# A change to a kernel

A Trainium2 kernel in raw Bass. Each change is traced through the code before it is run; then its result is given, and at the end why.

## The inputs

From the reference program:

~~~python
kernel_name = 'mk_gnn_resnorm_d1_gnn_r32_1c1727'
_drawn_inputs = setup_inputs
def setup_inputs(seed: int=0):
    np.random.seed(seed)
    _w = jnp.asarray
    def _rec_inputs():
        import jax
        import jax.numpy as jnp
        _gk = jax.random.key(seed)
        x = -0.001812 + 1 * jax.random.normal(jax.random.fold_in(_gk, 1), (3125, 32), jnp.float32)
        _s = jax.random.randint(jax.random.fold_in(_gk, 2), (25000,), 0, 3125, jnp.int32)
        _d = jax.random.randint(jax.random.fold_in(_gk, 3), (25000,), 0, 3125, jnp.int32)
        _loop = jnp.arange(3125, dtype=jnp.int32)
        src = jnp.concatenate([_s, _d, _loop])
        dst = jnp.concatenate([_d, _s, _loop])
        _o = jnp.argsort(dst, stable=True)
        src = src[_o]
        dst = dst[_o]
        edge_attr_10 = jax.random.uniform(jax.random.fold_in(_gk, 12), (53125, 10), jnp.float32, 0.0, 0.999998)
        edge_attr_3 = 0.00158508 + 0.999651 * jax.random.normal(jax.random.fold_in(_gk, 13), (53125, 3), jnp.float32)
        edge_weight = jax.random.uniform(jax.random.fold_in(_gk, 14), (53125,), jnp.float32, 0.0, 0.999997)
        return (x, src, dst, edge_attr_10, edge_attr_3, edge_weight)
    x, src, dst, edge_attr_10, edge_attr_3, edge_weight = _rec_inputs()
    def _L0_gnn_setup():
        import jax, jax.numpy as jnp
        import numpy as np
        SQRT3 = 3.0 ** 0.5
        def _mlp(emb, w1, w2):
            h = jax.nn.relu(emb @ w1 / jnp.sqrt(jnp.float32(w1.shape[0])))
            return h @ w2 / jnp.sqrt(jnp.float32(w2.shape[0]))
        key = jax.random.key(seed)
        ks = jax.random.split(key, 10)
        N, E = (10000, 5000)
        x = jax.random.normal(ks[0], (N, 32), jnp.float32)
        edge_src = jax.random.randint(ks[1], (E,), 0, N)
        edge_dst = jax.random.randint(ks[2], (E,), 0, N)
        edge_vec = jax.random.normal(ks[3], (E, 3), jnp.float32)
        emb = jax.random.uniform(ks[4], (E, 10), jnp.float32)
        norm = jax.random.uniform(ks[5], (E,), jnp.float32)
        fc1_w1 = jax.random.normal(ks[6], (10, 16), jnp.float32)
        fc1_w2 = jax.random.normal(ks[7], (16, 512), jnp.float32)
        fc2_w1 = jax.random.normal(ks[8], (10, 16), jnp.float32)
        fc2_w2 = jax.random.normal(ks[9], (16, 384), jnp.float32)
        return dict(x=x, edge_src=edge_src, edge_dst=edge_dst, edge_vec=edge_vec, emb=emb, norm=norm, num_nodes=N, fc1_w1=fc1_w1, fc1_w2=fc1_w2, fc2_w1=fc2_w1, fc2_w2=fc2_w2)
    _L0_gnn_all = _L0_gnn_setup()
    _L0_gnn_in = {k: v for k, v in _L0_gnn_all.items() if k in ('fc1_w1', 'fc1_w2', 'fc2_w1', 'fc2_w2')}
    del _L0_gnn_all
    return {'x': x, 'src': src, 'dst': dst, 'edge_attr_10': edge_attr_10, 'edge_attr_3': edge_attr_3, 'edge_weight': edge_weight, 'L0_gnn_fc1_w1': _L0_gnn_in['fc1_w1'], 'L0_gnn_fc1_w2': _L0_gnn_in['fc1_w2'], 'L0_gnn_fc2_w1': _L0_gnn_in['fc2_w1'], 'L0_gnn_fc2_w2': _L0_gnn_in['fc2_w2']}
def setup_inputs(seed=0):
    import zlib
    import numpy as np
    out = dict(_drawn_inputs(seed))
    spreads = {}
    factors = {}
    for name, (base, spread) in spreads.items():
        noise = np.random.default_rng([zlib.crc32(name.encode()), seed]).standard_normal(out[name].shape)
        drawn = base * np.exp(spread * noise) if base else spread * noise
        out[name] = jnp.asarray(drawn.astype(out[name].dtype))
    for name, factor in factors.items():
        out[name] = (out[name] * factor).astype(out[name].dtype)
    return out
~~~

## The kernel

This version passes the check below. Parts that the changes do not touch are left out, as marked.

~~~python
import math
from contextlib import ExitStack
import concourse.bass as bass
from concourse import mybir
F32 = mybir.dt.float32
BF16 = mybir.dt.bfloat16
I32 = mybir.dt.int32
ALU = mybir.AluOpType
ACT = mybir.ActivationFunctionType
AX = mybir.AxisListType
N = 3125
E = 53125
D = 32
TE = 128
T = 4
BE = TE * T
NB = -(-E // BE)
EP = NB * BE
TILES = NB * T
WIN = 42
PARTS = 3
OH = 10
P = 125
NT = N // P
OC = 40
HID = 10
SB = 12
SUPERS = -(-NB // SB)
CHUNK = 32 * NT
CA = 16
TA = CA * T
HALVES = ((0, 13), (13, NT))
SQRT3 = math.sqrt(3.0)
EPS = 1e-5
def program(nc, xp, xt, src_t, dst_t, base_t, bases_row, emb, vec_t, wgt, w1, w2a, w2b, out):
    ctx = ExitStack()
    with ctx:
        def sb(name, shape, dt=F32):
            return ctx.enter_context(nc.sbuf_tensor(name, shape, dt))
        def sem(name):
            return ctx.enter_context(nc.semaphore(name))
# ... lines 42 to 46 left out
        iota_i = sb("iota_i", [128, P], I32)
        iota = sb("iota", [128, P])
        rank_i = sb("rank_i", [128, WIN], I32)
        rank = sb("rank", [128, WIN], BF16)
        strip_sum = sb("strip_sum", [128, D])
# ... lines 52 to 55 left out
        sum_m = sb("sum_m", [128, 4, 8])
        rep_m = sb("rep_m", [128, 4, 16, 8], BF16)
        less = [sb(f"less{n}", [128, 128], BF16) for n in range(2)]
# ... lines 59 to 65 stand in the diff
        base_i = sb("base_i", [128, NB], I32)
        base_f = sb("base_f", [128, NB])
        bases = sb("bases", [1, NB], I32)
        place = sb("place", [128, TILES], BF16)
        wgt_s = sb("wgt_s", [128, TILES])
        r4 = sb("r4", [128, TILES, 4])
# ... lines 72 to 78 stand in the diff
        oht_r = [sb(f"oht{n}", [WIN, BE], BF16) for n in range(2)]
        emb_r = [sb(f"emb{n}", [96, BE], BF16) for n in range(3)]
        e_in = sb("e_in", [SB * HID, BE])
        e_rest = sb("e_rest", [SB * HID, BE])
        e_part = sb("e_part", [SB * HID, PARTS, BE], BF16)
# ... lines 84 to 87 left out
        h2_r = [sb(f"h2_{n}", [128, BE]) for n in range(3)]
        p_s = sb("p_s", [128, 4, BE])
        z_s = sb("z_s", [128, 4, BE])
# ... lines 91 to 97 stand in the diff
        ohs_r = [sb(f"ohs{n}", [128, T, WIN]) for n in range(2)]
        acc = sb("acc", [128, 4 * CHUNK])
        eo_all = sb("eo_all", [128, NB, T, OC])
        late = eo_all[:].rearrange("p b t c -> p (b t c)")
        at = [20 * T * OC]
        def early(rows, size):
            first = at[0]
            at[0] += size
            assert at[0] <= NB * T * OC
# ... lines 107 to 113 stand in the diff
        inv_t = early(128, TILES)
        tmp_t = early(128, TILES)
        place_f = early(128, TILES)
        bad = early(128, TILES)
        w1_s = early(96, 2 * 128).rearrange("p (n c) -> p n c", n=2)
        w1_mid = early(96, 128).bitcast(BF16).rearrange("p (n c) -> p n c", n=2)
        w2a_s = early(128, 2 * 128).rearrange("p (n c) -> p n c", n=2)
        xd = sb("xd", [128, T, D])
        dst_w = sb("dst_w", [128, T])
        eo_s = z_s[:, 0, 0:T * D].rearrange("p (t d) -> p t d", t=T)
        oh_w = z_s[:, 1:3, :].rearrange("p a e -> p (a e)")[:, 0:T * P].rearrange("p (t m) -> p t m", t=T)
        centre = sb("centre", [128, D])
        xt_n = sb("xt_n", [128, CHUNK])
        yn = sb("yn", [128, NT, D])
        sq = sb("sq", [128, NT, D])
        st = sb("st", [128, 6, NT])
        ps = ctx.enter_context(nc.psum_tensor("ps", [128, 8, 512], F32))
        f_ps = ps[:, 4, :]
        s2_ps = ps[:, 5, :]
        h1_ps = ps[:, 5, :]
        rows_ps = ps[:, 4, 0:T * D].rearrange("p (t d) -> p t d", t=T)
        h2_ps = ps[:, 6, :]
        v_ps = ps[:, 7, :]
        node_ps = ps[:, 6, 0:WIN]
        oht_ps = ps[0:WIN, 6, :].bitcast(BF16)[:, 0:BE]
        turned_ps = ps[:, 7, :]
        last_ps = ps[:, 0, :]
# ... lines 141 to 146 left out
        wgt_loaded = sem("wgt_loaded")
# ... lines 148 to 155 left out
        misfit_sum = sem("misfit_sum")
        misfits_ready = sem("misfits_ready")
# ... lines 158 to 161 left out
        x_part_ready = sem("x_part_ready")
        x_rest_ready = sem("x_rest_ready")
        x_stored = sem("x_stored")
# ... lines 165 to 200 left out
        fin_step = sem("fin_step")
        gsc_done = sem("gsc_done")
        tanh_done = sem("tanh_done")
        vec_step = sem("vec_step")
        e_free = sem("e_free")
        weighed = sem("weighed")
# ... lines 207 to 209 left out
        acc_done = sem("acc_done")
# ... lines 211 to 220 left out
        std_ready = sem("std_ready")
        y_ready = sem("y_ready")
        stored = sem("stored")
        block = ctx.enter_context(nc.Block())
        def real(m):
            return 0 <= m < NB
        STEPS = range(-5, NB + 6)
        @block.sync
        def _(sp):
            def load_window(m):
# ... lines 231 to 237 stand in the diff
                if m >= 3:
                    sp.wait_ge(h2_done, m - 2)
                for first in (0, 32, 64):
                    sp.dma_start(emb_r[m % 3][first:first + PARTS * HID], e_dram[:, m * HID:m * HID + HID, :]
                                 ).then_inc(emb_loaded[m % 3], 16)
            def load_super(q):
                rows = min(SB, NB - SB * q) * HID
                if q >= 1:
                    sp.wait_ge(e_part_ready, PARTS * q)
                sp.dma_start(e_in[0:rows], emb[SB * HID * q:SB * HID * q + rows, :]).then_inc(e_loaded, 16)
            def store_super(q):
                rows = min(SB, NB - SB * q) * HID
                sp.wait_ge(e_part_ready, PARTS * (q + 1))
                sp.dma_start(e_dram[:, SB * HID * q:SB * HID * q + rows, :].rearrange("n r e -> r n e"), e_part[0:rows]
                             ).then_inc(e_stored, 16)
            sp.dma_start(src_i[:, 0:TA], src_t[:, 0:TA]).then_inc(src_loaded, 16)
            sp.dma_start(xt_s, xp.rearrange("(p m) c -> p m c", p=P)).then_inc(xt_loaded, 16)
            load_super(0)
            sp.dma_start(bases[:], bases_row).then_inc(bases_loaded, 16)
            sp.dma_start(w1_s, w1).then_inc(weights_loaded, 16)
# ... lines 258 to 269 stand in the diff
            load_window(2)
            load_emb(1)
            load_window(3)
            sp.dma_start(vt[:, TA:TILES, :], vec_t[:, TA:TILES, :]).then_inc(vect_loaded, 16)
            sp.dma_start(src_i[:, TA:TILES], src_t[:, TA:TILES]).then_inc(src_loaded, 16)
            load_emb(2)
            sp.dma_start(wgt_s[:], wgt).then_inc(wgt_loaded, 16)
            for i in STEPS:
                if i == 3:
                    sp.dma_start(xt_n[:], xt).then_inc(nodes_loaded, 16)
# ... lines 280 to 287 left out
            sp.wait_ge(y_ready, 1)
            first, end = HALVES[0]
            sp.dma_start(out.rearrange("(p m) d -> p m d", p=P)[:, first:end, :], yn[0:P, first:end, :]).then_inc(stored, 16)
            sp.wait_ge(stored, 32)
        @block.gpsimd
        def _(pool):
            def gather(m, first, end):
                n = m % 4
                if first == 0 and m >= 4:
                    pool.wait_ge(fe_copied, m - 3)
                if first == 0 and m == CA:
                    pool.wait_ge(src_loaded, 32)
                for t in range(first, end):
                    nc.gpsimd.indirect_dma_start(
                        xs_r[n][:, t, :], None, xp, bass.IndirectOffsetOnAxis(src_i[:, m * T + t:m * T + t + 1], axis=0)
                    ).then_inc(gathered[n], 16)
            def rows_at_destinations(m):
                if m >= 1:
                    pool.wait_ge(rows_final, m)
                for t in range(T):
                    nc.gpsimd.indirect_dma_start(
                        xd[:, t, :], None, xp, bass.IndirectOffsetOnAxis(dst_i[:, m * T + t:m * T + t + 1], axis=0)
# ... lines 310 to 314 left out
            def rest_of_emb(q, n):
                rows = min(SB, NB - SB * q) * HID
                pool.wait_ge(e_part_ready, PARTS * q + n + 1)
                if n == 0:
                    nc.gpsimd.tensor_tensor(e_rest[0:rows], e_in[0:rows], e_part[0:rows, 0, :], ALU.subtract
                                            ).then_inc(e_rest_ready, 1)
                else:
                    nc.gpsimd.tensor_tensor(e_part[0:rows, 2, :], e_rest[0:rows], e_part[0:rows, 1, :], ALU.subtract
# ... lines 323 to 328 left out
            def directions(m):
                fe = fe_r[m % 2]
                r = r4[:, T * m:T * m + T, 1:4].unsqueeze(3).to_broadcast([128, T, 3, 16])
# ... lines 332 to 336 left out
                if m == CA:
                    pool.wait_ge(r4_ready, 2)
# ... lines 339 to 344 stand in the diff
            nc.gpsimd.iota(iota_i[:], pattern=[[1, P]], base=0, channel_multiplier=0).then_inc(pool_consts, 1)
            nc.gpsimd.iota(rank_i[:], pattern=[[1, WIN]], base=0, channel_multiplier=0).then_inc(pool_consts, 1)
            pool.wait_ge(pool_consts, 4)
            nc.gpsimd.affine_select(out=ident[:], in_=ident[:], compare_op=ALU.not_equal, fill=1.0, base=0,
# ... lines 349 to 352 left out
            gather(0, 0, 2)
            rest_of_emb(0, 0)
# ... lines 355 to 372 stand in the diff
            with pool.Else():
# ... lines 374 to 383 stand in the diff
                            gather(3, 2, T)
                        if i >= -1:
                            gather(i + 5, 0, T)
                    else:
                        if real(i + 5):
# ... lines 389 to 394 stand in the diff
        @block.scalar
        def _(act):
            def tanhs(k):
                act.wait_ge(gsc_done, k + 1)
                nc.scalar.activation(eo_all[:, k, :, 0:16], gsc[:], ACT.Tanh).then_inc(tanh_done, 1)
            def copy_oht(m):
# ... lines 401 to 403 left out
                nc.scalar.copy(oht_r[m % 2][:], oht_ps).then_inc(oht_copied, 1)
            def copy_f(m):
# ... lines 406 to 408 left out
                nc.scalar.copy(f_r[m % 2][:], f_ps).then_inc(f_copied, 1)
            def copy_u(k):
# ... lines 411 to 413 left out
                nc.scalar.copy(u_r[k % 2][:], s2_ps).then_inc(u_ready, 1)
            def copy_sources(m):
# ... lines 416 to 418 left out
                nc.scalar.copy(fe_r[m % 2][:, :, :, 0:8], xs_r[m % 4][:].rearrange("p t (g u) -> p t g u", u=8)
                               ).then_inc(fe_copied, 1)
            def copy_rows(m):
# ... lines 422 to 424 left out
                nc.scalar.copy(fe_r[m % 2][:, :, :, 8:16], rows_ps.rearrange("p t (g u) -> p t g u", u=8)
                               ).then_inc(rows_copied, 1)
            def copy_one_hot(k):
                act.wait_ge(oh_made, k + 1)
                if k >= 2:
                    act.wait_ge(node_done, k - 1)
                nc.scalar.copy(ohs_r[k % 2][:], oh_r[k % OH][:]).then_inc(ohs_ready, 1)
            def part_of_v(m, n):
                act.wait_ge(s1_step, 3 * m + n + 1)
                nc.scalar.copy(v_s[:], v_ps).then_inc(v_step, 1)
# ... lines 435 to 439 left out
            def hidden_2(m):
                act.wait_ge(h2_done, m + 1)
                if m >= 3:
                    act.wait_ge(z_done, m - 2)
                nc.scalar.activation(h2_r[m % 3][:], h2_ps, ACT.Relu, scale=1.0 / math.sqrt(10.0)).then_inc(h2_ready, 1)
            def part_of_emb(q, n):
                rows = min(SB, NB - SB * q) * HID
# ... lines 447 to 452 left out
                nc.scalar.copy(e_part[0:rows, n, :], (e_in if n == 0 else e_rest)[0:rows]).then_inc(e_part_ready, 1)
# ... lines 454 to 465 left out
            for n in range(PARTS):
                if n == 0:
# ... lines 468 to 474 stand in the diff
            act.dma_start(e_dram[:, 0:SB * HID, :].rearrange("n r e -> r n e"), e_part[0:SB * HID]).then_inc(e_stored, 16)
            copy_oht(0)
            act.wait_ge(emb_zeroed, 1)
            act.wait_ge(e_stored, 16)
# ... lines 479 to 484 stand in the diff
                    hidden_1(i + 1)
                if real(i):
# ... lines 487 to 497 left out
                if real(i - 3):
                    tanhs(i - 3)
                if real(i - 1):
                    copy_u(i - 1)
                if real(i + 2):
# ... lines 503 to 510 stand in the diff
                    nc.scalar.activation(nrm_t[:, TA:TILES], n2_t[:, TA:TILES], ACT.Sqrt).then_inc(norm_ready, 1)
            nc.scalar.activation(warmed[:], warm[:], ACT.Sqrt)
            for n, (first, end) in enumerate(HALVES):
                act.wait_ge(nodes_turned, n + 1)
                nc.scalar.activation(sq[:, first:end, :], yn[:, first:end, :], ACT.Square).then_inc(squared, 1)
            act.wait_ge(var_ready, 1)
            nc.scalar.activation(st[:, 2, :], st[:, 1, :], ACT.Sqrt).then_inc(std_ready, 1)
            first, end = HALVES[1]
            act.wait_ge(y_ready, 2)
            act.dma_start(out.rearrange("(p m) d -> p m d", p=P)[:, first:end, :], yn[0:P, first:end, :]).then_inc(stored, 16)
        @block.vector
        def _(dve):
# ... lines 523 to 527 left out
            def one_hot(m):
                nc.vector.tensor_tensor(oh_r[m % OH][:], rank[:].unsqueeze(1).to_broadcast([128, T, WIN]),
                                        place[:, T * m:T * m + T].unsqueeze(2).to_broadcast([128, T, WIN]),
# ... lines 531 to 537 stand in the diff
                    dve.wait_ge(vect_loaded, 16 if first == 0 else 32)
                    return nc.vector.tensor_tensor(r4[:, part, 1:4], vt[:, part], vt[:, part], ALU.mult)
                if step == 1:
                    return nc.vector.tensor_reduce(n2_t[:, part], r4[:, part, 1:4], AX.X, ALU.add)
# ... lines 542 to 544 left out
                if step == 3:
                    return nc.vector.tensor_tensor(tmp_t[:, part], n2_t[:, part], inv_t[:, part], ALU.mult)
                if step == 4:
                    return nc.vector.tensor_tensor(tmp_t[:, part], tmp_t[:, part], inv_t[:, part], ALU.mult)
                if step == 5:
                    return nc.vector.tensor_scalar(tmp_t[:, part], tmp_t[:, part], -0.5, 1.5, ALU.mult, ALU.add)
                if step == 6:
                    return nc.vector.tensor_tensor(inv_t[:, part], inv_t[:, part], tmp_t[:, part], ALU.mult)
                return nc.vector.tensor_tensor(r4[:, part, 1:4], vt[:, part],
                                               inv_t[:, part].unsqueeze(2).to_broadcast([128, end - first, 3]), ALU.mult)
            nc.vector.memset(warm[:], 1.0).then_inc(warm_set, 1)
            nc.vector.memset(r4[:, :, 0:1], 1.0).then_inc(setup_step, 1)
# ... lines 557 to 570 left out
            dve.wait_ge(x_rest_ready, 1)
            rest_of_x(1)
            link(nc.vector.tensor_tensor(place_f.rearrange("p (b t) -> p b t", t=T), dst_f[:].rearrange("p (b t) -> p b t", t=T),
                                         base_f[:].unsqueeze(2).to_broadcast([128, NB, T]), ALU.subtract))
# ... lines 575 to 579 left out
            link(nc.vector.tensor_scalar(bad, place_f, float(WIN), None, ALU.is_ge))
            link(nc.vector.scalar_tensor_tensor(out=bad, in0=place_f, scalar=0.0, in1=bad, op0=ALU.is_lt, op1=ALU.add))
            nc.vector.tensor_reduce(ext[:], bad, AX.X, ALU.add).then_inc(misfit_parts, 1)
# ... lines 583 to 588 stand in the diff
            nc.vector.tensor_tensor(w_first[64:96], w1_s[64:96], w1_mid[64:96], ALU.subtract).then_inc(weights_ready, 1)
# ... lines 590 to 597 stand in the diff
            nc.vector.tensor_copy(sum_m[:, 0:3, :], sel_w[:].unsqueeze(1).to_broadcast([128, 3, 8])).then_inc(consts_ready, 1)
            link(nc.vector.tensor_reduce(of_group[:], ident[:].rearrange("p (g c) -> p g c", g=4), AX.X, ALU.add))
            link(nc.vector.tensor_reduce(of_part[:], ident[:].rearrange("p (g n c) -> p n g c", g=4, n=4), AX.XY, ALU.add))
            nc.vector.tensor_scalar(less[1][:], ident[:], of_part[:, 2:3], -1.0, ALU.mult, ALU.mult).then_inc(rep_step, 1)
            link(nc.vector.tensor_tensor(of_part[:, 0:1], of_part[:, 0:1], of_part[:, 1:2], ALU.add))
            link(nc.vector.tensor_tensor(of_part[:, 1:2], of_part[:, 1:2], of_part[:, 2:3], ALU.add))
            link(nc.vector.tensor_tensor(of_part[:, 0:1], of_part[:, 0:1], of_part[:, 2:3], ALU.add))
            nc.vector.tensor_scalar(less[0][:], ident[:], of_part[:, 1:2], -1.0, ALU.mult, ALU.mult).then_inc(rep_step, 1)
            for g in range(4):
                link(nc.vector.tensor_scalar(sel_g[:, g, :], sel_w[:], of_group[:, g:g + 1], of_part[:, 0:1], ALU.mult, ALU.mult))
                nc.vector.tensor_copy(rep_m[:, g], sel_g[:, g, :].unsqueeze(1).to_broadcast([128, 16, 8])).then_inc(rep_step, 1)
            def late_constants():
                link(nc.vector.tensor_scalar(w_z[:], w_z[:], c2, None, ALU.mult))
                nc.vector.tensor_scalar(w_z[:, 0, 16:24], w_z[:, 0, 16:24], SQRT3, None, ALU.mult).then_inc(weights_ready, 1)
                nc.vector.tensor_copy(iota[:], iota_i[:]).then_inc(consts_ready, 1)
                link(nc.vector.tensor_reduce(strip_sum[:], ident[:].rearrange("p (g c) -> p c g", g=4), AX.X, ALU.add))
                nc.vector.tensor_scalar(centre[:], strip_sum[:], -1.0 / D, None, ALU.add).then_inc(consts_ready, 1)
            def products(m):
                dve.wait_ge(g_done, m + 1)
                dve.wait_ge(h1_ready, m + 1)
                nc.vector.tensor_tensor(p_s[:], ps[:, 0:4, :], h1_r[m % 2][:].unsqueeze(1).to_broadcast([128, 4, BE]),
                                        ALU.mult).then_inc(p_done, 1)
            def base_of(k):
                if k == 0:
                    dve.wait_ge(bases_loaded, 16)
                return dve.value_load(bases[0:1, k:k + 1], min_val=0, max_val=N - 1)
            def accumulate(k, base):
                dve.wait_ge(node_done, k + 1)
                if k == 0:
# ... lines 627 to 639 stand in the diff
                                        eo_all[:, k, :, 0:8].unsqueeze(2).to_broadcast([128, T, 3, 8]),
                                        ALU.mult).then_inc(eo_done, 1)
            def sum_along(m):
                dve.wait_ge(directed, m + 1)
                nc.vector.tensor_reduce(fe_r[m % 2][:, :, 0, 16:32], along_r[m % 2][:].rearrange("p t k u -> p t u k"), AX.X, ALU.add
                                        ).then_inc(along_done, 1)
            def products2(k):
                dve.wait_ge(rep_done, k + 1)
                dve.wait_ge(h2_ready, k + 1)
                nc.vector.tensor_tensor(z_s[:], ps[:, 0:4, :], h2_r[k % 3][:].unsqueeze(1).to_broadcast([128, 4, BE]),
                                        ALU.mult).then_inc(z_done, 1)
            def gates(k):
                dve.wait_ge(tr_done, k + 1)
                if k == 0:
                    dve.wait_ge(r4_ready, 1)
# ... lines 655 to 672 stand in the diff
                if real(i):
                    products(i)
                if real(i - 3):
                    gates(i - 3)
                if real(i - 1):
# ... lines 678 to 685 stand in the diff
                    gate_sums(i - 3)
                if real(i - 4):
                    outputs(i - 4)
# ... lines 689 to 694 left out
                for step, at_step in enumerate((0, 1, 3, 4, 5, 6, 7, 8)):
                    if i == at_step:
# ... lines 697 to 699 left out
                        if step == 1:
                            ins.then_inc(n2_ready, 1)
                        elif step == 7:
                            ins.then_inc(r4_ready, 1)
                        else:
                            ins.then_inc(r4_step, 1)
            with dve.If(flag):
                dve.wait_ge(acc_done, NB)
                nc.vector.memset(acc[:], 0.0).then_inc(fb_step, 1)
                dve.wait_ge(fb_step, 1)
                with dve.Fori(0, NB) as i:
                    nc.vector.tensor_copy(dst_w[:], dst_f[:, bass.ds(i * T, T)]).then_inc(fb_step, 1)
                    nc.vector.tensor_copy(eo_s, eo_all[:, bass.ds(i, 1), :, 8:OC].rearrange("p b t d -> p (b t) d")
                                          ).then_inc(fb_step, 1)
                    dve.wait_ge(fb_step, i * (2 + 2 * NT) + 3)
                    dve.sem_inc(fb_turn, 1)
                    with dve.Fori(0, NT) as m:
                        nc.vector.tensor_tensor(oh_w, iota[:].unsqueeze(1).to_broadcast([128, T, P]),
                                                dst_w[:].unsqueeze(2).to_broadcast([128, T, P]), ALU.is_equal).then_inc(fb_oh, 1)
                        dve.wait_ge(fb_oh, i * NT + m + 1)
                        nc.vector.tensor_scalar(dst_w[:], dst_w[:], -float(P), None, ALU.add).then_inc(fb_step, 1)
                        dve.wait_ge(fb_mm, i * NT + m + 1)
                        nodes = acc[0:D, bass.ds(m * P, P)]
                        nc.vector.tensor_tensor(nodes, nodes, ps[0:D, 0, 0:P], ALU.add).then_inc(fb_step, 1)
                        dve.wait_ge(fb_step, i * (2 + 2 * NT) + m * 2 + 5)
                nc.vector.engine_nop().then_inc(sums_ready, 1)
            with dve.Else():
                dve.wait_ge(acc_done, NB)
# ... lines 728 to 734 left out
            for first, end in HALVES:
                nc.vector.transpose(yn[:, first:end, :].rearrange("p m d -> p (m d)"),
                                    ps[:, 2:4, 0:CHUNK // 2].rearrange("p h (q m) -> p m h q", m=NT)[:, first:end]
# ... lines 738 to 746 left out
            nc.vector.tensor_scalar(st[:, 1, :], st[:, 5, :], 1.0 / D, EPS, ALU.mult, ALU.add).then_inc(var_ready, 1)
# ... lines 748 to 753 left out
            for first, end in HALVES:
                nc.vector.tensor_tensor(yn[:, first:end, :], yn[:, first:end, :],
                                        st[:, 3, first:end].unsqueeze(2).to_broadcast([128, end - first, D]),
                                        ALU.mult).then_inc(y_ready, 1)
        @block.tensor
        def _(pe):
            def turn_one_hot(m):
                pe.wait_ge(oh_made, m + 1)
                if m >= 1:
                    pe.wait_ge(oht_copied, m)
                if m >= 4:
                    pe.wait_ge(h2_ready, m - 3)
                if m >= 9:
                    pe.wait_ge(acc_done, m - 8)
                for t in range(T):
                    last = nc.tensor.transpose(oht_ps[:, TE * t:TE * t + TE], oh_r[m % OH][:, t, :], ident_h[:])
                last.then_inc(oht_turned, 1)
            def turn_features(m):
                pe.wait_ge(along_done, m + 1)
                pe.wait_ge(rows_copied, min(m + 2, NB))
# ... lines 774 to 777 left out
            def sum_1(m):
# ... lines 779 to 782 left out
                if m >= 3:
                    pe.wait_ge(e_free, m - 2)
# ... lines 785 to 791 left out
            def sum_2(k):
# ... lines 793 to 796 left out
                pe.wait_ge(h1_ready, min(k + 3, NB))
                for g in range(4):
                    last = nc.tensor.matmul(s2_ps[32 * g:32 * g + 32], w_z[:, min(g, 1), :], z_s[:, g, :],
                                            start=True, stop=True)
                last.then_inc(s2_done, 1)
            def over_nodes(k):
                pe.wait_ge(eo_done, k + 1)
                if k + 6 > NB:
                    pe.wait_ge(ohs_ready, k + 1)
                pe.wait_ge(h2_ready, min(k + 6, NB))
                for t in range(T):
                    last = nc.tensor.matmul(node_ps[32 * t:32 * t + 32], eo_all[:, k, t, 8:OC], ohs_r[k % 2][:, t, :],
                                            start=True, stop=True)
                last.then_inc(node_done, 1)
            def repeat(k):
                pe.wait_ge(p_done, min(k + 2, NB))
                pe.wait_ge(v_step, 3 * k + 3)
                for g in range(4):
                    last = nc.tensor.matmul(ps[:, g, :], rep_m[32 * g:32 * g + 32, g].rearrange("p j c -> p (j c)"), v_s[32 * g:32 * g + 32],
                                            start=True, stop=True)
                last.then_inc(rep_done, 1)
            def rows(m):
# ... lines 819 to 824 left out
                for t in range(T):
                    for n in range(PARTS):
                        last = nc.tensor.matmul(rows_ps[:, t, :], oht_r[m % 2][:, TE * t:TE * t + TE],
                                                window_r[m % 3][:, n, :], start=(n == 0), stop=(n == PARTS - 1))
                last.then_inc(rows_done, 1)
            def turn(k):
                pe.wait_ge(u_ready, k + 1)
                bank = 0 if k == NB - 1 else 7
                if k < NB - 1:
                    pe.wait_ge(v_step, 3 * min(k + 3, NB))
                if 1 <= k < NB - 1:
                    pe.wait_ge(e_free, k)
                for t in range(T):
                    last = nc.tensor.transpose(ps[:, bank, TE * t:TE * t + TE], u_r[k % 2][:, TE * t:TE * t + TE], ident[:])
                last.then_inc(tr_done, 1)
# ... lines 840 to 844 left out
            def hidden_2(m):
                pe.wait_ge(oht_copied, min(m + 4, NB))
                if m + 3 >= NB:
                    pe.wait_ge(acc_done, m - 5)
                nc.tensor.matmul(h2_ps, w_first[:, 1, :], emb_r[m % 3][:], start=True, stop=True).then_inc(h2_done, 1)
            def first_layer(m):
# ... lines 851 to 853 left out
                for g in range(4):
                    last = nc.tensor.matmul(ps[:, g, :], w_f[32 * g:32 * g + 32], f_r[m % 2][32 * g:32 * g + 32],
                                            start=True, stop=True)
                last.then_inc(g_done, 1)
            def misfits_of_all():
                pe.wait_ge(pool_consts, 5)
                pe.wait_ge(misfit_parts, 1)
                nc.tensor.matmul(ps[0:1, 7, 0:1], ext[:], ones[:], start=True, stop=True).then_inc(misfit_sum, 1)
            def keep_warm(n):
                for _ in range(n):
                    nc.tensor.matmul(ps[:, 1, 0:128], ident[:], ident[:], start=True, stop=True)
            def nodes_themselves():
                pe.wait_ge(nodes_loaded, 16)
                for h in range(2):
                    for g in range(4):
# ... lines 869 to 876 stand in the diff
                    over_nodes(i - 5)
                if real(i + 3):
# ... lines 879 to 886 stand in the diff
                    pe.wait_ge(misfits_ready, 1)
                if real(i + 1):
                    hidden_1(i + 1)
                if real(i):
# ... lines 891 to 897 stand in the diff
                if real(i - 1):
                    sum_2(i - 1)
                if real(i - 2):
# ... lines 901 to 908 stand in the diff
                    keep_warm(4)
                if i in (NB + 1, NB + 2):
                    keep_warm(8)
                if i == NB + 3:
                    keep_warm(4)
            with pe.If(flag):
                with pe.Fori(0, NB) as i:
                    with pe.Fori(0, NT) as m:
                        pe.wait_ge(fb_oh, i * NT + m + 1)
                        for t in range(T):
                            last = nc.tensor.matmul(ps[0:D, 0, 0:P], eo_s[:, t, :], oh_w[:, t, :],
# ... lines 920 to 924 left out
            for h in range(2):
                for g in range(4):
                    first = g * CHUNK + h * CHUNK // 2
                    last = nc.tensor.matmul(ps[32 * g:32 * g + 32, 2 + h, 0:CHUNK // 2], centre[:],
                                            acc[:, first:first + CHUNK // 2], start=False, stop=True)
            last.then_inc(nodes_summed, 1)
def kernel(x, src, dst, edge_attr_10, edge_attr_3, edge_weight,
# ... lines 932 to 936 left out
    def padded(a, fill):
        a = np.asarray(a)
        tail = np.empty((EP - E,) + a.shape[1:], a.dtype)
# ... lines 940 to 945 left out
    s, v = x[:, 0:8], x[:, 8:].reshape(N, 8, 3)
# ... lines 947 to 949 left out
    base = dst_p[::BE]
    w1 = np.zeros((3, 32, 2, 128), w11.dtype)
    w1[:, 0:PARTS * HID, 0] = np.tile(np.repeat(w11, 8, axis=1), (PARTS, 1))
    w1[:, 0:PARTS * HID, 1] = np.tile(np.repeat(w21, 8, axis=1), (PARTS, 1))
# ... lines 954 to 960 left out
    for n, kind in enumerate((2, 0, 4)):
# ... lines 962 to 977 left out
~~~

## The check

Each version is built for the chip and then run in the instruction-level simulator with its race detector on. The run must end, and the outputs must be finite and agree with the reference within bounds. A version can fail by a data race, a semaphore race, a deadlock, NaN or inf, wrong values, a read of memory that it has not written, or a refusal by the build. The simulator fills memory that was never written with NaN and refuses most reads of bytes that still belong to an earlier tile.

## Change 1, to the kernel above

~~~diff
--- before.py
+++ after.py
@@ -59,7 +59,7 @@
         w_first = sb("w_first", [96, 2, 128], BF16)
         w_f = sb("w_f", [128, 128])
         w_z = sb("w_z", [128, 2, D])
-        no_rows = sb("no_rows", [WIN, PARTS * D], BF16)
+        no_rows = sb("no_rows", [WIN, PARTS, D], BF16)
         src_i = sb("src_i", [128, TILES], I32)
         dst_i = sb("dst_i", [128, TILES], I32)
         dst_f = sb("dst_f", [128, TILES])
@@ -72,7 +72,7 @@
         ext = sb("ext", [128, 1])
         misfits = sb("misfits", [1, 1], I32)
         e_dram = nc.dram_tensor("e_dram", (PARTS, NB * HID, BE), BF16, kind="Internal").ap()
-        x_dram = nc.dram_tensor("x_dram", (N + WIN, PARTS * D), BF16, kind="Internal").ap()
+        x_dram = nc.dram_tensor("x_dram", (PARTS, N + WIN, D), BF16, kind="Internal").ap()
         xs_r = [sb(f"xs{n}", [128, T, D]) for n in range(4)]
         window_r = [sb(f"window{n}", [WIN, PARTS, D], BF16) for n in range(3)]
         oh_r = [sb(f"oh{n}", [128, T, WIN], BF16) for n in range(OH)]
@@ -91,7 +91,6 @@
         u_r = [sb(f"u{n}", [128, BE]) for n in range(2)]
         v_s = sb("v_s", [128, BE], BF16)
         m1 = sb("m1", [128, T, 4, 16])
-        m2 = sb("m2", [128, T, 2, 16])
         gsc = sb("gsc", [128, T, 16])
         m4 = sb("m4", [128, T, 3, 8])
         m5_r = [sb(f"m5_{n}", [128, T, 3, 8]) for n in range(2)]
@@ -107,7 +106,7 @@
             return late[0:rows, first:first + size]
         xt_s = early(P, NT * D).rearrange("p (m c) -> p m c", m=NT)
         x_rest = early(P, NT * D).rearrange("p (m c) -> p m c", m=NT)
-        x_part = early(P, PARTS * NT * D // 2).bitcast(BF16).rearrange("p (m n c) -> p m n c", n=PARTS, m=NT)
+        x_part = early(P, PARTS * NT * D // 2).bitcast(BF16).rearrange("p (n m c) -> p n m c", n=PARTS, m=NT)
         vt = early(128, 3 * TILES).rearrange("p (e k) -> p e k", k=3)
         n2_t = early(128, TILES)
         nrm_t = early(128, TILES)
@@ -231,7 +230,7 @@
                 if m >= 3:
                     sp.wait_ge(rows_done, m - 2)
                 base = sp.value_load(bases[0:1, m:m + 1], min_val=0, max_val=N - 1)
-                sp.dma_start(window_r[m % 3][:], x_dram[bass.ds(base, WIN), :].rearrange("m (n c) -> m n c", n=PARTS)
+                sp.dma_start(window_r[m % 3][:], x_dram[:, bass.ds(base, WIN), :].rearrange("n m c -> m n c")
                              ).then_inc(window_loaded[m % 3], 16)
             def load_emb(m):
                 sp.wait_ge(e_stored, 16 * (m // SB + 1))
@@ -258,12 +257,12 @@
             sp.dma_start(w2a_s, w2a).then_inc(weights_loaded, 16)
             sp.dma_start(w_z[:].rearrange("p n c -> p (n c)"), w2b).then_inc(weights_loaded, 16)
             sp.wait_ge(zeroed, 1)
-            sp.dma_start(x_dram[N:N + WIN, :], no_rows[:]).then_inc(x_stored, 16)
-            sp.wait_ge(x_part_ready, PARTS)
-            sp.dma_start(x_dram[0:N, :].rearrange("(p m) c -> p m c", p=P), x_part.rearrange("p m n c -> p m (n c)")
-                         ).then_inc(x_stored, 16)
+            sp.dma_start(x_dram[:, N:N + WIN, :].rearrange("n m c -> m n c"), no_rows[:]).then_inc(x_stored, 16)
+            for n in range(PARTS):
+                sp.wait_ge(x_part_ready, n + 1)
+                sp.dma_start(x_dram[n, 0:N, :].rearrange("(p m) c -> p m c", p=P), x_part[:, n, :, :]).then_inc(x_stored, 16)
             sp.wait_ge(bases_loaded, 16)
-            sp.wait_ge(x_stored, 32)
+            sp.wait_ge(x_stored, 64)
             load_window(0)
             load_window(1)
             sp.wait_ge(emb_zeroed, 3)
@@ -339,6 +338,13 @@
                 nc.gpsimd.tensor_tensor(along_r[m % 2][:], fe[:, :, 1:4, 0:16], r, ALU.mult)
                 nc.gpsimd.tensor_tensor(fe[:, :, 1:4, 16:32], fe[:, :, 0:1, 0:16].to_broadcast([128, T, 3, 16]), r,
                                         ALU.mult).then_inc(directed, 1)
+            def gated(k):
+                gates = eo_all[:, k, :, 0:16]
+                pool.wait_ge(tanh_done, k + 1)
+                if k == 0:
+                    pool.wait_ge(wgt_loaded, 16)
+                nc.gpsimd.tensor_tensor(gates, gates, wgt_s[:, T * k:T * k + T].unsqueeze(2).to_broadcast([128, T, 16]),
+                                        ALU.mult).then_inc(weighed, 1)
             nc.gpsimd.memset(no_rows[:], 0.0).then_inc(zeroed, 1)
             nc.gpsimd.memset(ones[:], 1.0).then_inc(pool_consts, 1)
             nc.gpsimd.memset(ident[:], 0.0).then_inc(pool_consts, 1)
@@ -355,18 +361,21 @@
             gather(0, 2, 3)
             rest_of_emb(0, 1)
             gather(0, 3, T)
-            gather(1, 0, T)
-            gather(2, 0, 1)
+            gather(1, 0, 3)
             pool.wait_ge(r4_ready, 1)
             pool.wait_ge(misfits_ready, 1)
             flag = pool.value_load(misfits[0:1, 0:1], min_val=0, max_val=EP)
             with pool.If(flag):
                 for i in STEPS:
+                    if i == -4:
+                        gather(1, 3, T)
                     if real(i + 3):
                         rows_at_destinations(i + 3)
                         directions(i + 3)
+                    if real(i - 4):
+                        gated(i - 4)
                     if i == -3:
-                        gather(2, 1, T)
+                        gather(2, 0, T)
                     if real(i + 4) and i + 4 >= 3:
                         gather(i + 4, 0, T)
                     later_emb(i)
@@ -374,10 +383,12 @@
                 pool.sem_inc(rows_final, NB)
                 for i in STEPS:
                     if i < 1:
+                        if i == -4:
+                            gather(1, 3, T)
                         if real(i + 3):
                             directions(i + 3)
                         if i == -3:
-                            gather(2, 1, T)
+                            gather(2, 0, T)
                         if i == -2:
                             gather(3, 0, 2)
                         if i == -1:
@@ -389,6 +400,8 @@
                             gather(i + 5, 0, 3)
                         if real(i + 3):
                             directions(i + 3)
+                        if real(i - 4):
+                            gated(i - 4)
                         later_emb(i)
                         if real(i + 5):
                             gather(i + 5, 3, T)
@@ -468,7 +481,7 @@
                     act.wait_ge(xt_loaded, 16)
                 else:
                     act.wait_ge(x_rest_ready, n)
-                nc.scalar.copy(x_part[:, :, n, :], xt_s if n == 0 else x_rest).then_inc(x_part_ready, 1)
+                nc.scalar.copy(x_part[:, n, :, :], xt_s if n == 0 else x_rest).then_inc(x_part_ready, 1)
                 if n < 2:
                     part_of_emb(0, n)
             act.wait_ge(e_part_ready, PARTS)
@@ -479,6 +492,8 @@
             for first in (0, 32, 64):
                 act.dma_start(emb_r[0][first:first + PARTS * HID], e_dram[:, 0:HID, :]).then_inc(emb_loaded[0], 16)
             for i in STEPS:
+                if real(i):
+                    hidden_2(i)
                 if real(i):
                     part_of_v(i, 0)
                 if real(i + 1):
@@ -503,8 +518,6 @@
                     copy_f(i + 2)
                 if real(i - 4):
                     copy_one_hot(i - 4)
-                if real(i + 1):
-                    hidden_2(i + 1)
                 later_emb(i)
                 if i == 2:
                     act.wait_ge(n2_ready, 2)
@@ -531,7 +544,7 @@
                                         ALU.is_equal).then_inc(oh_made, 1)
             def rest_of_x(n):
                 dve.wait_ge(x_part_ready, n + 1)
-                nc.vector.tensor_tensor(x_rest, xt_s if n == 0 else x_rest, x_part[:, :, n, :], ALU.subtract).then_inc(x_rest_ready, 1)
+                nc.vector.tensor_tensor(x_rest, xt_s if n == 0 else x_rest, x_part[:, n, :, :], ALU.subtract).then_inc(x_rest_ready, 1)
             def directions(step, first, end):
                 part = slice(first, end)
                 if step == 0:
@@ -583,6 +596,8 @@
             c1, c2 = 0.25 / math.sqrt(32.0), 1.0 / 16.0
             dve.wait_ge(weights_loaded, 48)
             link(nc.vector.tensor_copy(w_first[:], w1_s))
+            dve.wait_ge(misfit_sum, 1)
+            nc.vector.tensor_copy(misfits[:], ps[0:1, 7, 0:1]).then_inc(misfits_ready, 1)
             link(nc.vector.tensor_tensor(w1_s, w1_s, w_first[:], ALU.subtract))
             link(nc.vector.tensor_copy(w1_mid, w1_s))
             nc.vector.tensor_copy(w_first[32:64], w1_mid[32:64]).then_inc(weights_ready, 1)
@@ -590,8 +605,6 @@
             link(nc.vector.tensor_scalar(w_f[:], w2a_s[:, 1, :], c1 * SQRT3, None, ALU.mult))
             nc.vector.scalar_tensor_tensor(out=w_f[:], in0=w2a_s[:, 0, :], scalar=c1, in1=w_f[:], op0=ALU.mult,
                                            op1=ALU.add).then_inc(weights_ready, 1)
-            dve.wait_ge(misfit_sum, 1)
-            nc.vector.tensor_copy(misfits[:], ps[0:1, 7, 0:1]).then_inc(misfits_ready, 1)
             one_hot(3)
             link(nc.vector.tensor_reduce(sel_w[:], ident[:].rearrange("p (j c) -> p c j", j=16), AX.X, ALU.add))
             link(nc.vector.memset(sum_m[:, 3:4, :], 0.0))
@@ -627,13 +640,6 @@
                     dve.wait_ge(acc_zeroed, 1)
                 nodes = acc[:, bass.ds(base, WIN)]
                 nc.vector.tensor_tensor(nodes, nodes, node_ps, ALU.add).then_inc(acc_done, 1)
-            def gated(k):
-                gates = eo_all[:, k, :, 0:16]
-                dve.wait_ge(tanh_done, k + 1)
-                if k == 0:
-                    dve.wait_ge(wgt_loaded, 16)
-                nc.vector.tensor_tensor(gates, gates, wgt_s[:, T * k:T * k + T].unsqueeze(2).to_broadcast([128, T, 16]),
-                                        ALU.mult).then_inc(weighed, 1)
             def outputs(k):
                 dve.wait_ge(weighed, k + 1)
                 nc.vector.tensor_tensor(eo_all[:, k, :, 16:OC].rearrange("p t (u k) -> p t k u", k=3), m5_r[k % 2][:],
@@ -655,18 +661,18 @@
                 if k == CA:
                     dve.wait_ge(r4_ready, 2)
                 e_ps = (last_ps if k == NB - 1 else turned_ps).rearrange("p (t g c) -> p t g c", t=T, g=4)
-                r = r4[:, T * k:T * k + T, :].unsqueeze(3).to_broadcast([128, T, 4, 16])
-                nc.vector.tensor_tensor(m1[:], e_ps[:, :, :, 0:16], r, ALU.mult).then_inc(fin_step, 1)
                 r = r4[:, T * k:T * k + T, 1:4].unsqueeze(3).to_broadcast([128, T, 3, 8])
                 nc.vector.tensor_tensor(m4[:], e_ps[:, :, 0:1, 16:24].to_broadcast([128, T, 3, 8]), r,
                                         ALU.mult).then_inc(vec_step, 1)
+                r = r4[:, T * k:T * k + T, :].unsqueeze(3).to_broadcast([128, T, 4, 16])
+                if k >= 1:
+                    dve.wait_ge(gsc_done, k)
+                nc.vector.tensor_tensor(m1[:], e_ps[:, :, :, 0:16], r, ALU.mult).then_inc(fin_step, 1)
                 dve.wait_ge(vec_step, k + 1)
                 nc.vector.tensor_tensor(m5_r[k % 2][:], m4[:], e_ps[:, :, 1:4, 16:24], ALU.add).then_inc(e_free, 1)
             def gate_sums(k):
-                dve.wait_ge(fin_step, 2 * k + 1)
-                nc.vector.tensor_tensor(m2[:], m1[:, :, 0:2, :], m1[:, :, 2:4, :], ALU.add).then_inc(fin_step, 1)
-                dve.wait_ge(fin_step, 2 * k + 2)
-                nc.vector.tensor_tensor(gsc[:], m2[:, :, 0, :], m2[:, :, 1, :], ALU.add).then_inc(gsc_done, 1)
+                dve.wait_ge(fin_step, k + 1)
+                nc.vector.tensor_reduce(gsc[:], m1[:].rearrange("p t g u -> p t u g"), AX.X, ALU.add).then_inc(gsc_done, 1)
             for i in STEPS:
                 if i == NB + 4:
                     flag = dve.value_load(misfits[0:1, 0:1], min_val=0, max_val=EP)
@@ -678,8 +684,6 @@
                     products2(i - 1)
                 if real(i - 5):
                     base = base_of(i - 5)
-                if real(i - 4):
-                    gated(i - 4)
                 if real(i - 5):
                     accumulate(i - 5, base)
                 if real(i - 3):
@@ -869,8 +873,12 @@
                         nc.tensor.matmul(ps[32 * g:32 * g + 32, 2 + h, 0:CHUNK // 2], centre[32 * g:32 * g + 32],
                                          xt_n[32 * g:32 * g + 32, h * CHUNK // 2:(h + 1) * CHUNK // 2], start=True, stop=False)
             for i in STEPS:
+                if i == -4:
+                    turn_one_hot(0)
                 if real(i - 1):
                     repeat(i - 1)
+                if real(i):
+                    hidden_2(i)
                 if real(i):
                     sum_1(i)
                 if real(i - 5):
@@ -879,8 +887,6 @@
                     rows(i + 3)
                 if i == -4:
                     misfits_of_all()
-                    keep_warm(8)
-                if i == -3:
                     keep_warm(8)
                 if i == -1:
                     pe.wait_ge(weights_ready, 3)
@@ -891,7 +897,7 @@
                     less_part(i, 0)
                 if real(i + 1):
                     first_layer(i + 1)
-                if real(i + 4):
+                if real(i + 4) and i + 4 >= 1:
                     turn_one_hot(i + 4)
                 if real(i):
                     less_part(i, 1)
@@ -901,8 +907,6 @@
                     turn(i - 2)
                 if real(i + 2):
                     turn_features(i + 2)
-                if real(i + 1):
-                    hidden_2(i + 1)
                 if i == NB:
                     flag = pe.value_load(misfits[0:1, 0:1], min_val=0, max_val=EP)
                     nodes_themselves()
~~~

### Trace

1. Hunks in order.
- `no_rows` becomes [WIN, PARTS, D] and `x_dram` becomes (PARTS, N+WIN, D). `m2` goes. `x_part` is viewed n-major.
- The window DMA reads the new layout. The x store splits into three, and the wait on `x_stored` becomes 64.
- Pool gains `gated`; DVE loses it. `gather(1)` and `gather(2)` are split differently.
- ACT: `x_part[:, n, :, :]`; `hidden_2(i)` opens step i, where `hidden_2(i+1)` stood late.
- DVE: the `misfits` copy moves up. `gates` swaps m4 and m1 and gains a `gsc_done` wait. `gate_sums` becomes one reduce.
- PE: `turn_one_hot(0)` opens step -4, `hidden_2(i)` follows `repeat(i-1)`, and one `keep_warm(8)` goes.

2. x layout. One store from `no_rows` and three from `x_part` add 4*16 = 64 to `x_stored`; `sp.wait_ge(x_stored, 64)` asks for all of them, so no partial count is used. Store n waits `x_part_ready` >= n+1, which is the ACT copy of part n. The window read gives [42, 3, 32], the shape of `window_r`. The `x_part` size is unchanged and m runs contiguously per n. This part is in order.

3. Gathers. `gather(1,0,3)`, then `gather(1,3,T)` at i = -4 and `gather(2,0,T)` at i = -3, in both branches. Each slot still gets four gathers, 64 in all. `gather(2)` has first == 0, but its wait needs m >= 4, so nothing changes there. The consumer's wait is in left-out lines.

4. `misfits`. DVE now waits `misfit_sum` after its first weight copy. PE reaches `misfits_of_all` after `turn_one_hot(0)`, which waits `oh_made` >= 1. `one_hot(3)` stands later on DVE; the lines that issue `one_hot(0)` and make `ident_h` are left out, so whether they precede cannot be read here. The writes go to bank 6 (turn) and bank 7 (misfits), and nothing else printed touches bank 7 then.

5. Bank 6 with `hidden_2` moved. At PE step i: `hidden_2(i)` waits `oht_copied` >= i+4, the turn of step i-1. `over_nodes(i-5)` waits `h2_ready` >= i+1, meaning ACT has read `hidden_2(i)`. `turn_one_hot(i+4)` waits `h2_ready` >= i+1 and `acc_done` >= i-4, which is `accumulate(i-5)`. For the tail, m = NB-3 waits `acc_done` >= NB-8, which is `accumulate(NB-9)` from the step before. Bank 6 stays exclusive.

6. Does the new order cycle? ACT `hidden_2(i)` needs PE `hidden_2(i)`, behind `repeat(i-1)`, which needs `p_done` i+1. `products(i)` needs `h1_ready` i+1 from ACT step i-1, and DVE reaches it past `outputs(i-5)`, which needs Pool `gated(i-5)`, which needs `tanhs(i-5)` on ACT step i-2. All point backwards. No cycle appears.

7. `gated` on Pool. Operands `eo_all` and `wgt_s` are SBUF, legal for GpSimd. It waits `tanh_done` k+1 and, at k = 0, `wgt_loaded`. `outputs(k)` waits `weighed` k+1, now from Pool alone. `eo_done` then covers `over_nodes`' read of columns 8 to 16. k runs 0..NB-1 for i = 4..NB+3, inside STEPS. These data flows are ordered.

8. `gates` and `gate_sums`. m1 is [128,T,4,16]; the reduce over g gives [128,T,16], the sum of the four products, fp32. `fin_step` now rises once per k, so `fin_step` >= k+1 fits. `gates(k)` waits `gsc_done` >= k before overwriting m1. `e_free` comes from the m5 add after the m1 instruction, in FIFO order, so bank 7 is read out by then.

9. The removed DVE `gated` also removes `dve.wait_ge(tanh_done, k + 1)`. What did that wait protect? In step i, the old `gated(i-4)` waited for `tanhs(i-4)` before `gate_sums(i-3)` rewrote the single buffer `gsc`, which `tanhs` reads: `activation(eo_all[:, k, :, 0:16], gsc[:], ACT.Tanh)`. Is another edge left from `tanhs(k-1)` to `gate_sums(k)`?

10. Middle trip, i = 20, k = 17. DVE does `accumulate(15)` before `gate_sums(17)`. It waits `node_done` 16; `over_nodes(15)` waits `h2_ready` 21, which is ACT `hidden_2(20)`, the opening of ACT step 20. `tanhs(16)` is in ACT step 19, and ACT is strict FIFO. Ordered. At the tail, `over_nodes` waits `ohs_ready` k+1; `copy_one_hot(i-5)` stands after `tanhs(i-4)` in ACT step i-1. Ordered too.

11. First trip with a predecessor, i = 4, k = 1. `accumulate(-1)` does not exist, since `real(i - 5)` is false. DVE step 4 before `gate_sums(1)` is `products(4)`, `gates(1)`, `products2(3)`. Their waits:
- `h1_ready` 5: `hidden_1(4)`, ACT step 3, before `tanhs(0)`.
- `g_done` 5: `first_layer(4)`, PE step 3.
- `tr_done` 2: `turn(1)`, PE step 3, with `u_ready` 2 from ACT step 2 and `v_step` 12.
- `h2_ready` 4: `hidden_2(3)`, the opening of ACT step 3.
- `rep_done` 4: `repeat(3)`, needing `p_done` 5 and `v_step` 12, that is `part_of_v(3, 2)`.
- `gsc_done` 1, `vec_step` 2 and `fin_step` 2: DVE itself.

12. Can PE's earlier queue supply the edge? Everything before `repeat(3)` is in PE steps up to 3. The ACT instructions after `tanhs(0)` in step 3 are `copy_u(2)`, `copy_f(5)` and `later_emb(3)`; the first two feed `turn(2)` and `first_layer(5)`, both PE step 4 behind `repeat(3)`. The loop's remaining copies and parts of v can only stand in the left-out block ahead of `tanhs`. `turn_one_hot(7)` asks `h2_ready` 4 and `sum_2(2)` asks `h1_ready` 5, both before `tanhs(0)`. Some waits in `rows`, `sum_1` and `first_layer` are left out, but what they consume comes from earlier ACT work.

13. Other routes: `outputs(0)` does wait `weighed` 1, which implies `tanhs(0)`, yet it is placed after `gate_sums(1)` in step 4. The wait added in `gates` is on `gsc_done`, DVE's own count. So the DVE write of `gsc` for k = 1 has no printed order after the ACT read of `gsc` for k = 0. The overview page of the Trainium skill says engines run independently except where a semaphore orders them.

14. Weighing. Values would probably survive, since the tanh is short and the DVE work between is long, but the unordered pair holds on every run of the program. The layout, bank 6 and deadlock questions closed. The left-out PE waits and the position of `one_hot(0)` leave some doubt. The forecast is a data race on `gsc`, `tanhs(0)` against `gate_sums(1)`.

Verdict before the run: it fails with a data race (chance of passing: 27 in 100).

### Result

The version failed with a data race.

~~~text
RaceCondition: Single-core race (core 0)
WRITE(gsc) without proper synchronization with prior op READ(gsc) which is Activation instruction #66, but this WRITE is only synchronized with Activation instructions through #65.
Prior Instruction I-8434 : ACT Activation wait:S[gsc_done]>=1 out=[dt.float32@eo_all_set:[[16640, 128], [40, 4], [1, 16]]] in=[dt.float32@gsc_set:[[64, 128], [1, 64]], 0, 1, 0] func=ActivationFunctionType.Tanh  update:S[tanh_done]++1
Current Instruction I-11834 : DVE TensorReduce wait:S[fin_step]>=2 out=[dt.float32@gsc_set:[[64, 128], [1, 64]]] in=[dt.float32@m1_set:[[256, 128], [64, 4], [1, 16], [16, 4]]] op=AluOpType.add axis=AxisListType.X  update:S[gsc_done]++1
~~~

## Trying a fix

Steps 9 to 13 found it: ACT #66, waiting `gsc_done` >= 1, is `tanhs(0)`; the DVE reduce, waiting `fin_step` >= 2, is `gate_sums(1)`, ordered only through ACT #65. The writer of `gsc` needs `tanh_done` >= k itself, leaving `gated` on Pool.

~~~diff
--- before.py
+++ after.py
@@ -672,4 +672,6 @@
                 nc.vector.tensor_tensor(m5_r[k % 2][:], m4[:], e_ps[:, :, 1:4, 16:24], ALU.add).then_inc(e_free, 1)
             def gate_sums(k):
+                if k >= 1:
+                    dve.wait_ge(tanh_done, k)
                 dve.wait_ge(fin_step, k + 1)
                 nc.vector.tensor_reduce(gsc[:], m1[:].rearrange("p t g u -> p t u g"), AX.X, ALU.add).then_inc(gsc_done, 1)
~~~

The count k is reached by `tanhs(k-1)`, so its read ends before `gate_sums(k)` writes. `tanhs(k)` waits for that write, so no later increment disturbs the wait. In step i the removed DVE `gated(i-4)` asked for the same count, i-3, earlier in the step, so a cycle is unlikely. A fault in left-out lines, or one past the first race, remains possible. Chance of passing: 88 in 100.

The patched version failed with a data race.

~~~text
RaceCondition: Single-core race (core 0)
WRITE(m4) without proper synchronization with prior op READ(m4) which is DVE instruction #1089, but this WRITE is only synchronized with DVE instructions through #1088.
Prior Instruction I-15344 : DVE TensorTensor wait:S[vec_step]>=103 out=[dt.float32@m5_0_set:[[96, 128], [1, 96]]] in=[dt.float32@m4_set:[[96, 128], [1, 96]], dt.float32@ps_set+3632:[[4096, 128], [128, 4], [32, 3], [1, 8]]] op=AluOpType.add  update:S[e_free]++1
Current Instruction I-15366 : DVE TensorTensor wait:S[tr_done]>=104 out=[dt.float32@m4_set:[[96, 128], [1, 96]]] in=[dt.float32@ps_set+16:[[4096, 128], [128, 4], [0, 3], [1, 8]], dt.float32@r4_set+1649:[[1664, 128], [4, 4], [1, 3], [0, 8]]] op=AluOpType.mult  update:S[vec_step]++1
~~~

### A second try, on top of the first

The `gsc` race is gone; another that it hid shows at the last block. READ #1089, which waited `vec_step` >= 103, is the m5 add of `gates(102)`; the WRITE, waiting `tr_done` >= 104, is the m4 multiply of `gates(103)`. Up to k = 102, `turn(k)` waits `e_free` >= k, so `tr_done` covers that add; `turn(NB - 1)` skips the wait. Before the change `gate_sums(102)` waited for m2, issued after the add; the single reduce waits `fin_step` >= 103, the m1 multiply now standing between m4 and the add, hence #1088. The change's `gsc_done` wait would cover the add, since the reduce follows it, but stands after the m4 write. A repair must put an observed completion before m4; moving that wait serves both m4 and m1.

~~~diff
--- before.py
+++ after.py
@@ -663,9 +663,9 @@
                 e_ps = (last_ps if k == NB - 1 else turned_ps).rearrange("p (t g c) -> p t g c", t=T, g=4)
                 r = r4[:, T * k:T * k + T, 1:4].unsqueeze(3).to_broadcast([128, T, 3, 8])
+                if k >= 1:
+                    dve.wait_ge(gsc_done, k)
                 nc.vector.tensor_tensor(m4[:], e_ps[:, :, 0:1, 16:24].to_broadcast([128, T, 3, 8]), r,
                                         ALU.mult).then_inc(vec_step, 1)
                 r = r4[:, T * k:T * k + T, :].unsqueeze(3).to_broadcast([128, T, 4, 16])
-                if k >= 1:
-                    dve.wait_ge(gsc_done, k)
                 nc.vector.tensor_tensor(m1[:], e_ps[:, :, :, 0:16], r, ALU.mult).then_inc(fin_step, 1)
                 dve.wait_ge(vec_step, k + 1)
~~~

At k = 103 the wait counts the reduce of `gate_sums(102)`, issued after the m5 add on the same in-order engine, so the add has finished before m4 is rewritten. The reduce stands earlier in DVE's program, so no cycle arises. `outputs(103)` reaches its m5 through `gsc_done`, `tanh_done` and `weighed`. Only the tail remains unrun, part of it in left-out lines. Chance of passing: 88 in 100.

The patched version passed the check.

The run confirms the two waits together; none tested the moved wait alone, and the patched version was not run on a chip. Both conflicting pairs are now ordered, so the patch cures them. It makes m4 wait for the previous reduce on each trip from k = 1, though only k = 103 lacked the order. `turn(0)` has no `e_free` wait, since the code has `if 1 <= k < NB - 1`; nothing precedes it.

## Why change 1 failed

The rule for `gsc` is on the overview page of the Trainium skill: engines run in parallel, semaphores order them, and unsynchronised access to the same memory is a real hazard. With the wait of `gated` gone from DVE, a chip could compute the first tanh from overwritten sums; no run shows how often.

For m4 the rule is that issue order on DVE is no completion: the check asks that the write be ordered after the end of the earlier read, or of a later compute instruction on that engine, by a wait of DVE's own or an explicit drain, or through another engine, as `e_free` and `tr_done` do through PE up to k = 102. No run shows whether a chip would meet this pair: `accumulate(100)`, `gate_sums(102)` and `outputs(101)` stand between the add and the m4 write on DVE.

The trace in hindsight. Step 11 decided the first fault, on trip k = 1. Step 9 had named the removed wait, and step 10 rightly cleared the middle trip and the tail for `gsc`. The message settles the doubt of step 12, which rested on left-out lines: nothing in them orders the pair. Step 4 also rested on left-out lines, about where `one_hot(0)` is issued; the run that passed shows that `turn_one_hot(0)` ahead of `misfits_of_all` does not deadlock.

Step 8 missed the second fault: it checked the new wait for m1, but not the m4 write that the swap had put ahead of that wait, nor what the merged reduce no longer waits for. In step 14, the guess that values would survive is not tested by any run.

To carry over. When a helper moves to another engine, list each wait that leaves with it and check which later accesses relied on it. Try the first trips separately, where later-stage calls that supply an indirect order do not exist yet, and the last trip, where a special case may skip a wait. When two instructions are swapped or merged, check again which completions the remaining waits count.
